# A change to a kernel

A Trainium2 kernel in raw Bass. Each change is traced through the code before it is run; then its result is given, and at the end why.

## The inputs

From the reference program:

~~~python
kernel_name = 'mk_rec_standalone_d1_rec_r8_4cb43b'
~~~

The reference program's inputs, by name, type and shape:

~~~text
r_inputs: float32 [2048, 51, 128]
L0_rec_gru_W: float32 [128, 384]
L0_rec_gru_U: float32 [128, 384]
L0_rec_gru_b: float32 [2, 384]
L0_rec_att_W1: float32 [512, 128]
L0_rec_att_b1: float32 [128]
L0_rec_att_W2: float32 [128, 64]
L0_rec_att_b2: float32 [64]
L0_rec_att_W3: float32 [64, 1]
L0_rec_att_b3: float32 [1]
L0_rec_au_Wu: float32 [128, 128]
L0_rec_au_bu: float32 [128]
L0_rec_au_Uu: float32 [128, 128]
L0_rec_au_Wr: float32 [128, 128]
L0_rec_au_br: float32 [128]
L0_rec_au_Ur: float32 [128, 128]
L0_rec_au_Wc: float32 [128, 128]
L0_rec_au_bc: float32 [128]
L0_rec_au_Uc: float32 [128, 128]
L0_rec_bn_gamma: float32 [256]
L0_rec_bn_beta: float32 [256]
L0_rec_bn_mean: float32 [256]
L0_rec_bn_var: float32 [256]
L0_rec_d_W1: float32 [256, 256]
L0_rec_d_b1: float32 [256]
L0_rec_d_W2: float32 [256, 128]
L0_rec_d_b2: float32 [128]
L0_rec_f_W: float32 [128, 1]
L0_rec_f_b: float32 [1]
~~~

## The kernel

This version passes the check below. Parts that the changes do not touch are left out, as marked.

~~~python
from contextlib import ExitStack
import concourse.bass as bass
from concourse import mybir
ALU = mybir.AluOpType
ACT = mybir.ActivationFunctionType
F32 = mybir.dt.float32
F16 = mybir.dt.float16
I32 = mybir.dt.int32
P = 128
H = P // 2
CH = 512
NC = 4
# ... lines 13 to 15 left out
NEWTON = 4
B_XH, B_A1, B_HH, B_R, B_A2, B_GHH, B_Z, B_GXH = range(8)
B_SCORE, B_GR, B_GU = B_R, B_R, B_Z
B_PAIR = (B_XH, B_A2)
B_R0, B_Z0, B_XH0 = (B_R, B_A2), (B_Z, B_GHH), (B_XH, B_HH)
# ... lines 21 to 27 stand in the diff
    at, out = 0, {}
    for name, n in widths:
        out[name] = slice(at, at + n)
        at += n
# ... lines 32 to 34 left out
PACK_ATT, N_ATT = columns([("W1b", P), ("W1c", P), ("W1a_W1d_W2", 2 * P + H), ("w3", 1),
                           ("b1", 1), ("b2", 1), ("b3", 1)])
PACK_REST, N_REST = columns([("gated", 6 * P), ("b_gated", 3), ("gamma", 2), ("beta", 2), ("mean", 2), ("var", 2),
                             ("D1", 4 * P), ("D2", 2 * P), ("F", 1), ("b_d1", 2), ("b_d2", 1), ("b_f", 1)])
def rec_kernel(nc, xs, pack_gru, pack_state, pack_att, pack_rest, out):
    T = xs.shape[0] - 1
    NB = xs.shape[2]
    assert NB == NC * CH and xs.shape[1] == P
    ITEMS = NC * T
    LAG = 10
    HIST = 3 * NC
    LOOP_LO = 4 * NC
    LOOP_HI = ITEMS - NC
    LAST = ITEMS + LAG + 1
# ... lines 49 to 61 left out
        return low in (FIRST_SCORED, LAST_SCORED) or (low % NC == SCORED % NC and NC <= low - SCORED < ITEMS - NC)
# ... lines 63 to 65 left out
        if isinstance(n, int) and n in (FIRST_SCORED, LAST_SCORED):
# ... lines 67 to 75 left out
    with ExitStack() as ctx:
        def sb(name, shape, dt=F32):
            return ctx.enter_context(nc.sbuf_tensor(name, shape, dt))
        def sem(name):
            return ctx.enter_context(nc.semaphore(name))
# ... lines 81 to 83 left out
        p_rest = sb("p_rest", [P, N_REST])
# ... lines 85 to 94 left out
        bn_t = sb("bn_t", [P, 6, 2])
        x32 = sb("x32", [P, NC, CH])
        x_hi = sb("x_hi", [P, NC, CH], F16)
        x_lo = sb("x_lo", [P, NC, CH], F16)
        h32 = sb("h32", [P, NC, CH])
        h_hi = sb("h_hi", [P, HIST, CH], F16)
        h_lo = sb("h_lo", [P, HIST, CH], F16)
        g32 = sb("g32", [P, NC, CH])
# ... lines 103 to 109 stand in the diff
        t = sb("t", [P, 2, CH])
        hc = sb("hc", [P, 2, CH])
        d = sb("d", [P, 2, CH])
        hn = sb("hn", [P, 2, CH])
        hn_hi = sb("hn_hi", [P, 2, CH], F16)
        hn_lo = sb("hn_lo", [P, 2, CH], F16)
        a1_hi = sb("a1_hi", [P, NC, CH], F16)
        a1_lo = sb("a1_lo", [P, NC, CH], F16)
        a2_hi = sb("a2_hi", [P, 2, CH], F16)
        a2_lo = sb("a2_lo", [P, 2, CH], F16)
        s_rows = sb("s_rows", [P, CH])
        score_rows = nc.dram_tensor("score_rows", (NC, CH), F32, kind="Internal").ap()
        gr = sb("gr", [P, 2, CH])
# ... lines 123 to 129 stand in the diff
        y1 = sb("y1", [P, 2, 2, CH])
        y2p = sb("y2p", [P, 2, CH])
        y2 = sb("y2", [P, 2, CH])
        y = c_news
        ps = ctx.enter_context(nc.psum_tensor("ps", [P, 8, CH], F32))
        gru_b = p_gru[:, PACK_GRU["b"]]
        b_h, b_hs = gru_b[:, 2:3], gru_b[:, 5:6]
        b_gated = p_rest[:, PACK_REST["b_gated"]]
        dw1 = p_rest[:, PACK_REST["D1"]]
        dw2 = p_rest[:, PACK_REST["D2"]].rearrange("p (k m) -> p k m", k=2)
        gru_landed, state_landed = sem("gru_landed"), sem("state_landed")
        att_landed, rest_landed = sem("att_landed"), sem("rest_landed")
        news_landed = [sem(f"news_landed{c}") for c in range(NC)]
        x_landed = [sem(f"x_landed{c}") for c in range(NC)]
        zeroed, warm = sem("zeroed"), sem("warm")
        prep = sem("prep")
        b_ready = sem("b_ready")
        gru_half, gru_split = sem("gru_half"), sem("gru_split")
        state_half, state_split = sem("state_half"), sem("state_split")
        att_half, att_split = sem("att_half"), sem("att_split")
        gated_half, gated_split = sem("gated_half"), sem("gated_split")
        bn_ready = sem("bn_ready")
        news_pe, c_ready = sem("news_pe"), sem("c_ready")
        xhi_ready, xlo_ready = sem("xhi_ready"), sem("xlo_ready")
        r_pe, hh_pe, z_pe, xh_pe = sem("r_pe"), sem("hh_pe"), sem("z_pe"), sem("xh_pe")
        r_ready, z_ready, hc_ready = sem("r_ready"), sem("z_ready"), sem("hc_ready")
        t1_ready, t2_ready = sem("t1_ready"), sem("t2_ready")
        d_ready, e_ready, h_ready = sem("d_ready"), sem("e_ready"), sem("h_ready")
        d_early = sem("d_early")
        hhi_ready, hlo_ready = sem("hhi_ready"), sem("hlo_ready")
        hn_ready, hnhi_ready, hnlo_ready = sem("hn_ready"), sem("hnhi_ready"), sem("hnlo_ready")
        a1_pe, a1p_ready, a1hi_ready, a1lo_ready = sem("a1_pe"), sem("a1p_ready"), sem("a1hi_ready"), sem("a1lo_ready")
        a2_pe, a2p_ready = [sem(f"a2_pe{p}") for p in range(2)], [sem(f"a2p_ready{p}") for p in range(2)]
        a2hi_ready, a2lo_ready = [sem(f"a2hi_ready{p}") for p in range(2)], [sem(f"a2lo_ready{p}") for p in range(2)]
        score_pe, s_ready = sem("score_pe"), sem("s_ready")
        rows_stored, score_landed = sem("rows_stored"), sem("score_landed")
        gr_pe, ghh_pe, gxh_pe, gu_pe = sem("gr_pe"), sem("ghh_pe"), sem("gxh_pe"), sem("gu_pe")
        gr_ready, gu_ready, gc_ready = sem("gr_ready"), sem("gu_ready"), sem("gc_ready")
# ... lines 168 to 176 stand in the diff
        block = ctx.enter_context(nc.Block())
        @block.sync
        def _(sp):
            def load_x(step, c):
                return sp.dma_start(x32[:, c, :], xs[step, :, c * CH:(c + 1) * CH])
            def load_news(c):
                sp.dma_start(news[:, c, :], xs[T, :, c * CH:(c + 1) * CH]).then_inc(news_landed[c], 16)
            sp.dma_start(p_gru[:, :], pack_gru).then_inc(gru_landed, 16)
# ... lines 185 to 187 left out
            sp.dma_start(p_state[:, :], pack_state).then_inc(state_landed, 16)
            sp.dma_start(p_att[:, :], pack_att).then_inc(att_landed, 16)
            load_news(0)
            load_news(1)
            def load_step(step, c):
                sp.wait_ge(xlo_ready, 4 * step + (c - 3))
                load_x(step, c).then_inc(x_landed[c], 16)
            def spread_scores(scored, used, stored):
                sp.wait_ge(s_ready, scored)
                if used is not None:
                    sp.wait_ge(gus_ready, used)
                sp.dma_start(score_rows[:, :], s_rows[0:P:P // NC, :]).then_inc(rows_stored, 16)
                sp.wait_ge(rows_stored, stored)
                sp.dma_start(score[:, :, :], score_rows.partition_broadcast(P)).then_inc(score_landed, 16)
# ... lines 202 to 207 left out
            sp.dma_start(p_rest[:, :], pack_rest).then_inc(rest_landed, 16)
# ... lines 209 to 213 left out
                    spread_scores(NC, None, 16)
            with sp.Fori(4, T) as step:
                for c in range(NC):
# ... lines 217 to 224 stand in the diff
        @block.gpsimd
        def _(pool):
            g = nc.gpsimd
            g.memset(hn_hi[:, 0, :], 0.0).then_inc(warm, 1)
            g.memset(ones[:, :], 1.0).then_inc(zeroed, 1)
            g.memset(g32[:, :, :], 0.0).then_inc(zeroed, 1)
            def state_news(item, count):
                c, k = item % NC, item % 2
                if isinstance(item, int) and item < NC:
                    pool.wait_ge(news_landed[c], 16)
                pool.wait_ge(h_ready, count)
                g.tensor_tensor(hn[:, k, :], h32[:, c, :], news[:, c, :], ALU.mult).then_inc(hn_ready, 1)
            def state_news_low(item, count):
                k = item % 2
                pool.wait_ge(hnhi_ready, count)
                g.tensor_tensor(hn_lo[:, k, :], hn[:, k, :], hn_hi[:, k, :], ALU.subtract).then_inc(hnlo_ready, 1)
            def state_low(item, count):
                c = item % NC
                pool.wait_ge(hhi_ready, count)
                g.tensor_tensor(h_lo[:, item % HIST, :], h32[:, c, :], h_hi[:, item % HIST, :], ALU.subtract).then_inc(hlo_ready, 1)
            def input_low(item, count):
                c = item % NC
                pool.wait_ge(xhi_ready, count)
                g.tensor_tensor(x_lo[:, c, :], x32[:, c, :], x_hi[:, c, :], ALU.subtract).then_inc(xlo_ready, 1)
            def split_state():
# ... lines 250 to 254 left out
                g.tensor_tensor(lo, p_state[:, :], hi, ALU.subtract).then_inc(state_split, 1)
            def early(low):
# ... lines 257 to 260 left out
                if has(low - LAG - 1):
                    gated_share(low - LAG - 1, low - LAG, 4 * NC)
                if has(low - 1):
# ... lines 264 to 273 stand in the diff
            split_state()
            def slot(s0, off):
                low = off + (s0 if isinstance(s0, int) else LOOP_LO)
                def at(lag):
                    return s0 + (off - lag + 1)
                def landed(lag):
                    return 4 * (s0 + (off - lag - (low - lag) % NC)) + 16
                if has(low - LAG - 4) and has(low - LAG - 4 + NC):
                    c = (low - LAG - 4) % NC
                    pool.wait_ge(ghi_ready, at(LAG + 4))
                    g.tensor_tensor(g_lo[:, c, :], g32[:, c, :], g_hi[:, c, :], ALU.subtract).then_inc(glo_ready, 1)
                if has(low - 1):
                    state_news(low - 1, at(1))
                if has(low - LAG - 1):
                    c, k = (low - LAG - 1) % NC, (low - LAG - 1) % 2
                    pool.wait_ge(gu_ready, at(LAG + 1))
                    pool.wait_ge(score_landed, landed(LAG + 1))
                    g.tensor_tensor(gus[:, k, :], gu[:, k, :], score[:, c, :], ALU.mult).then_inc(gus_ready, 1)
# ... lines 292 to 294 left out
                if has(low):
                    c, k = low % NC, low % 2
                    pool.wait_ge(hc_ready, at(0))
                    g.tensor_tensor(d[:, k, :], h32[:, c, :], hc[:, k, :], ALU.subtract).then_inc(d_ready, EARLY + 1 if low == EARLY else 1)
# ... lines 299 to 304 left out
            with pool.Fori(LOOP_LO, LOOP_HI, HIST) as s0:
                for off in range(HIST):
                    slot(s0, off)
            for s in range(LOOP_HI, ITEMS):
                slot(s - s % NC, s % NC)
            def gated_low(item):
                c = item % NC
                pool.wait_ge(ghi_ready, item + 1)
                g.tensor_tensor(g_lo[:, c, :], g32[:, c, :], g_hi[:, c, :], ALU.subtract).then_inc(glo_ready, 1)
            def late(low):
                item = low - LAG
                if low == ITEMS:
                    gated_low(item - 4)
                if low == ITEMS:
# ... lines 319 to 339 stand in the diff
        def _(act):
            a = nc.scalar
            a.dma_start(x32[:, 0, :], xs[0, :, 0:CH]).then_inc(x_landed[0], 16)
            act.wait_ge(zeroed, 1)
            a.activation(spare[:, :], ones[:, 0:1], ACT.Sigmoid)
            def reset_first(c):
                act.wait_ge(r_pe, c + 1)
                a.activation(r[:, c % 2, :], ps[:, B_R0[c % 2], :], ACT.Sigmoid, bias=b_zr[:, 1:2]).then_inc(r_ready, 1)
            def candidate_first(c):
                act.wait_ge(t2_ready, c + 1)
                a.activation(hc[:, c % 2, :], t[:, c % 2, :], ACT.Tanh, bias=b_h).then_inc(hc_ready, 1)
            def update_first(c):
                act.wait_ge(z_pe, c + 1)
                a.activation(ps[:, B_Z0[c % 2], :], ps[:, B_Z0[c % 2], :], ACT.Sigmoid, bias=b_keep[:, 0:1],
                             scale=-1.0).then_inc(z_ready, 1)
            def state_high(item, count):
                act.wait_ge(h_ready, count)
                a.activation(h_hi[:, item % HIST, :], h32[:, item % NC, :], ACT.Copy).then_inc(hhi_ready, 1)
            def state_news_high(item, count):
                act.wait_ge(hn_ready, count)
                a.activation(hn_hi[:, item % 2, :], hn[:, item % 2, :], ACT.Copy).then_inc(hnhi_ready, 1)
# ... lines 361 to 363 left out
            def news_part(c):
                act.wait_ge(news_pe, c + 1)
                a.activation(c_news[:, c, :], ps[:, B_NEWS[c], :], ACT.Identity,
                             bias=p_att[:, PACK_ATT["b1"]]).then_inc(c_ready, 1)
# ... lines 368 to 413 left out
            def relu_2(p, count):
                act.wait_ge(a2_pe[p], count)
                a.activation(ps[:, B_PAIR[p], :], ps[:, B_PAIR[p], :], ACT.Relu, bias=b_att2[:, 0:1],
                             scale=w3_col[:, 3:4]).then_inc(a2p_ready[p], NC)
# ... lines 418 to 420 left out
            def score_rows_of(count, stored, bank=B_SCORE):
# ... lines 422 to 424 left out
                a.activation(s_rows[:, :], ps[:, bank, :], ACT.Sigmoid,
                             bias=p_att[:, PACK_ATT["b3"]]).then_inc(s_ready, NC)
# ... lines 427 to 468 left out
            def slot(s0, off):
# ... lines 470 to 472 left out
                def late(lag):
                    return s0 + (off - lag + 1 - NC)
# ... lines 475 to 498 left out
                if has(low - LAG):
                    act.wait_ge(gu_pe, at(LAG))
                    a.activation(gu[:, (low - LAG) % 2, :], ps[:, B_GU, :], ACT.Sigmoid, bias=b_gated[:, 0:1]).then_inc(gu_ready, 1)
                if has(low + 3):
                    input_high(low + 3, 4 * (s0 + (off + 3 - (low + 3) % NC)) + 16, at(1))
                if has(low):
                    k = low % 2
                    act.wait_ge(t2_ready, at(0))
                    a.activation(hc[:, k, :], t[:, k, :], ACT.Tanh, bias=b_h).then_inc(hc_ready, 1)
                if has(low - LAG - 3) and has(low - LAG - 3 + NC):
                    c = (low - LAG - 3) % NC
                    act.wait_ge(g_ready, at(LAG + 3))
                    a.activation(g_hi[:, c, :], g32[:, c, :], ACT.Copy).then_inc(ghi_ready, 1)
                if has(low - LAG):
                    act.wait_ge(gr_pe, late(LAG))
                    a.activation(gr[:, (low - LAG) % 2, :], ps[:, B_GR, :], ACT.Sigmoid, bias=b_gated[:, 1:2]).then_inc(gr_ready, 1)
                if has(low):
                    act.wait_ge(z_pe, at(0))
                    a.activation(ps[:, B_Z, :], ps[:, B_Z, :], ACT.Sigmoid, bias=b_zr[:, 0:1]).then_inc(z_ready, 1)
            for s in range(NC, EARLY):
                early(s)
            for s in range(EARLY, LOOP_LO):
                slot(s - s % NC, s % NC)
            with act.Fori(LOOP_LO, LOOP_HI, HIST) as s0:
                for off in range(HIST):
                    slot(s0, off)
            b_d1, b_d2 = p_rest[:, PACK_REST["b_d1"]], p_rest[:, PACK_REST["b_d2"]]
# ... lines 526 to 532 stand in the diff
                    a.activation(y1p[:, c % 2, k, :], ps[:, B_D1[c][k], :], ACT.Identity,
                                 bias=b_d1[:, k:k + 1]).then_inc(y1p_ready, 1)
            def head_2(c):
                act.wait_ge(d2_pe, c + 1)
# ... lines 537 to 547 stand in the diff
                    score_rows_of(scored(low - 1), 4 * scored(low - 1) - 16, late_score_bank(low - 1))
                if pairs_of(low - 1):
                    relu_2(0, ITEMS)
                    high_2(0, ITEMS)
                act.wait_ge(gt2_ready, item - NC)
                a.activation(ps[:, gxh_bank(item - 1), :], gt[:, (item - 1) % 2, :], ACT.Tanh, bias=b_gated[:, 2:3]).then_inc(gc_ready, 1)
                if low == ITEMS:
                    state_high((ITEMS - 1) % HIST, ITEMS)
                if pairs_of(low - 1):
                    relu_2(1, ITEMS)
                    high_2(1, ITEMS)
                if has(low - 2):
                    relu_1_high(low - 2, low - 1)
                if low == ITEMS:
                    state_news_high(ITEMS - 1, ITEMS)
                if has(item):
# ... lines 564 to 594 stand in the diff
            head_2(1)
# ... lines 596 to 603 stand in the diff
            v = nc.vector
            def split(lo, src, half, ready):
                n = src.shape[1] // P
                hi_part = w_hi[:, lo:lo + n, :].rearrange("p k m -> p (k m)")
                lo_part = w_lo[:, lo:lo + n, :].rearrange("p k m -> p (k m)")
                v.tensor_copy(hi_part, src).then_inc(half, 1)
                dve.wait_ge(half, 1)
                v.tensor_tensor(lo_part, src, hi_part, ALU.subtract).then_inc(ready, 1)
            def split_gated_low(k):
# ... lines 613 to 615 left out
                v.tensor_tensor(lo, p_rest[:, PACK_REST["gated"]][:, 3 * k * P:(3 * k + 3) * P], hi, ALU.subtract).then_inc(gated_split, 1)
# ... lines 617 to 620 left out
            def prepare_att_1():
                w1a, w1b, w1c = att_w[:, 0:P], p_att[:, PACK_ATT["W1b"]], p_att[:, PACK_ATT["W1c"]]
                dve.wait_ge(att_landed, 16)
                v.tensor_tensor(w1_news[:, :], w1b, w1c, ALU.add).then_inc(prep, 1)
                v.tensor_tensor(w1a, w1a, w1b, ALU.subtract).then_inc(prep, 1)
# ... lines 626 to 662 left out
            def gated_state(item, count):
                dve.wait_ge(ge_ready, count)
                v.tensor_tensor(g32[:, item % NC, :], g32[:, item % NC, :], ps[:, gxh_bank(item), :], ALU.add).then_inc(g_ready, 1)
            var, scale, shift, u, root = bn_t[:, 0, :], bn_t[:, 4, :], bn_t[:, 5, :], bn_t[:, 1, :], bn_t[:, 2, :]
            def bn_guess():
                v.tensor_scalar(var, p_rest[:, PACK_REST["var"]], BN_EPS, None, ALU.add).then_inc(bn_ready, 1)
                dve.wait_ge(bn_ready, 1)
                v.tensor_scalar(u.bitcast(I32), var.bitcast(I32), 1, None, ALU.logical_shift_right).then_inc(bn_ready, 1)
                dve.wait_ge(bn_ready, 2)
                v.tensor_scalar(root.bitcast(I32), u.bitcast(I32), -1, RSQRT_MAGIC, ALU.mult, ALU.add).then_inc(bn_ready, 1)
            def bn_newton(i):
                dve.wait_ge(bn_ready, 4 * i + 3)
                v.tensor_tensor(u, root, root, ALU.mult).then_inc(bn_ready, 1)
                dve.wait_ge(bn_ready, 4 * i + 4)
                v.tensor_tensor(u, u, var, ALU.mult).then_inc(bn_ready, 1)
                dve.wait_ge(bn_ready, 4 * i + 5)
                v.tensor_scalar(u, u, -0.5, 1.5, ALU.mult, ALU.add).then_inc(bn_ready, 1)
                dve.wait_ge(bn_ready, 4 * i + 6)
                v.tensor_tensor(root, root, u, ALU.mult).then_inc(bn_ready, 1)
            def bn_fold():
                dve.wait_ge(bn_ready, 4 * NEWTON + 3)
                v.tensor_tensor(scale, root, p_rest[:, PACK_REST["gamma"]], ALU.mult).then_inc(bn_ready, 1)
                dve.wait_ge(bn_ready, 4 * NEWTON + 4)
# ... lines 686 to 695 stand in the diff
                    low_2(0, paired(low - 1))
                dve.wait_ge(hh_pe, low - NC + 1)
                dve.wait_ge(r_ready, low + 1)
                v.scalar_tensor_tensor(out=t[:, k, :], in0=ps[:, B_HH, :], scalar=b_hs,
                                       in1=r[:, k, :], op0=ALU.add, op1=ALU.mult).then_inc(t1_ready, NC + 1 if low == NC else 1)
# ... lines 701 to 711 left out
                v.tensor_tensor(t[:, k, :], t[:, k, :], ps[:, B_XH, :], ALU.add).then_inc(t2_ready, 1)
                attention_1_low(item, item + 1)
                dve.wait_ge(hc_ready, low + 1)
                v.tensor_tensor(d[:, k, :], h32[:, low % NC, :], ps[:, B_HC, :], ALU.subtract).then_inc(d_early, 1)
# ... lines 716 to 728 left out
            def slot(s0, off):
# ... lines 730 to 732 left out
                def late(lag):
                    return s0 + (off - lag + 1 - NC)
                if pairs_of(low - 1):
                    low_2(0, paired(s0 + (off - 1)))
# ... lines 737 to 740 left out
                if pairs_of(low - 1):
                    low_2(1, paired(s0 + (off - 1)))
                if has(low):
                    k = low % 2
                    dve.wait_ge(hh_pe, late(0))
                    dve.wait_ge(r_ready, at(0))
                    v.scalar_tensor_tensor(out=t[:, k, :], in0=ps[:, B_HH, :], scalar=b_hs,
                                           in1=r[:, k, :], op0=ALU.add, op1=ALU.mult).then_inc(t1_ready, 1)
                if has(low - LAG - 1):
                    gated_step(low - LAG - 1, at(LAG + 1))
                if has(low):
                    k = low % 2
                    dve.wait_ge(t1_ready, at(0))
                    dve.wait_ge(xh_pe, at(0))
                    v.tensor_tensor(t[:, k, :], t[:, k, :], ps[:, B_XH, :], ALU.add).then_inc(t2_ready, 1)
                if has(low - LAG - 1):
# ... lines 757 to 762 stand in the diff
                    dve.wait_ge(gr_ready, late(LAG))
                    v.tensor_tensor(gt[:, k, :], gr[:, k, :], ps[:, B_GHH, :], ALU.mult).then_inc(gt1_ready, 1)
                if has(low):
                    dve.wait_ge(d_ready, at(0))
                    dve.wait_ge(z_ready, at(0))
                    v.tensor_tensor(ps[:, B_Z, :], d[:, low % 2, :], ps[:, B_Z, :], ALU.mult).then_inc(e_ready, 1)
                if has(low - LAG):
                    k = (low - LAG) % 2
                    dve.wait_ge(gxh_pe, at(LAG))
                    dve.wait_ge(gt1_ready, late(LAG))
                    v.tensor_tensor(gt[:, k, :], gt[:, k, :], ps[:, B_GXH, :], ALU.add).then_inc(gt2_ready, 1)
                if has(low):
                    dve.wait_ge(e_ready, at(0))
                    v.tensor_tensor(h32[:, low % NC, :], hc[:, low % 2, :], ps[:, B_Z, :], ALU.add).then_inc(h_ready, 1)
            dve.wait_ge(gru_landed, 16)
            v.tensor_tensor(b_zr[:, :], gru_b[:, 0:2], gru_b[:, 3:5], ALU.add).then_inc(b_ready, 1)
            split(W_Z, p_gru[:, PACK_GRU["W"]], gru_half, gru_split)
            dve.wait_ge(b_ready, 1)
            v.tensor_scalar(b_keep[:, :], b_zr[:, 0:1], -1.0, None, ALU.mult).then_inc(b_ready, 1)
# ... lines 782 to 818 left out
                slot(s - s % NC, s % NC)
            with dve.Fori(LOOP_LO, LOOP_HI, HIST) as s0:
                for off in range(HIST):
# ... lines 822 to 832 stand in the diff
                    dve.wait_ge(d2_pe, c - 1)
                v.scalar_tensor_tensor(out=y1[:, c % 2, k, :], in0=y1p[:, c % 2, k, :], scalar=LEAKY,
                                       in1=y1p[:, c % 2, k, :], op0=ALU.mult, op1=ALU.max).then_inc(y1_ready, 1)
            def head_2(c):
                dve.wait_ge(y2p_ready, c + 1)
                if c >= 2:
# ... lines 839 to 854 stand in the diff
                    attention_1_news(low - 2, low - 1)
                gated_difference(item - 1, item)
                if pairs_of(low - 1):
# ... lines 858 to 866 stand in the diff
                    k = item % 2
# ... lines 868 to 875 stand in the diff
                    v.tensor_tensor(gt[:, k, :], gt[:, k, :], ps[:, gxh_bank(item), :], ALU.add).then_inc(gt2_ready, 1)
                if low == ITEMS:
# ... lines 878 to 889 stand in the diff
            for k in range(2):
                head_1(2, k)
            head_2(1)
            for k in range(2):
                head_1(3, k)
            head_2(2)
            head_2(3)
        @block.tensor
        def _(pe):
            m = nc.tensor
            def split_product(bank, w, hi, lo, start, stop):
                m.matmul(ps[:, bank, :], w_hi[:, w, :], hi, start=start, stop=False)
                m.matmul(ps[:, bank, :], w_hi[:, w, :], lo, start=False, stop=False)
                return m.matmul(ps[:, bank, :], w_lo[:, w, :], hi, start=False, stop=stop)
            def news_part(c):
# ... lines 905 to 910 left out
                m.matmul(ps[:, B_NEWS[c], :], w1_news[:, :], news[:, c, :], start=True, stop=True).then_inc(news_pe, 1)
# ... lines 912 to 951 left out
            def scores(count, bank=B_SCORE):
                for p in range(2):
                    pe.wait_ge(a2lo_ready[p], count)
                for part in (a2_hi, a2_lo):
                    for p in range(2):
                        done = m.matmul(ps[p * H:(p + 1) * H, bank, :], w3_pair[:, :], part[:, p, :],
                                        start=part is a2_hi, stop=part is a2_lo)
                done.then_inc(score_pe, NC)
            def attention_2(p):
                done = None
                for w, a1 in ((w_hi, a1_hi), (w_lo, a1_hi), (w_hi, a1_lo)):
                    for k in range(2):
                        done = m.matmul(ps[k * H:(k + 1) * H, B_PAIR[p], :], w[:, A_2, 0:H], a1[:, 2 * p + k, :],
# ... lines 965 to 1036 left out
            def slot(s0, off):
# ... lines 1038 to 1040 left out
                def late(lag):
                    return s0 + (off - lag + 1 - NC)
# ... lines 1043 to 1099 left out
                if score_of(low):
                    if gated:
                        pe.wait_ge(gr_ready, late(LAG))
                    elif gru:
                        pe.wait_ge(r_ready, at(0))
                    scores(scored(s0 + off))
                if pairs_of(low):
# ... lines 1107 to 1110 left out
                    pe.wait_ge(a2lo_ready[1], paired(s0 + (off - NC)))
# ... lines 1112 to 1118 left out
                slot(s - s % NC, s % NC)
            with pe.Fori(LOOP_LO, LOOP_HI, HIST) as s0:
                for off in range(HIST):
                    slot(s0, off)
# ... lines 1123 to 1142 stand in the diff
                elif c == 1:
                    pe.wait_ge(g_ready, ITEMS - 1)
                else:
                    pe.wait_ge(y2p_ready, c - 1)
                bank = B_D2[c % 2]
                pe.wait_ge(y1_ready, 2 * c + 2)
                m.matmul(ps[:, bank, :], dw2[:, 0, :], y1[:, c % 2, 0, :], start=True, stop=False)
                m.matmul(ps[:, bank, :], dw2[:, 1, :], y1[:, c % 2, 1, :], start=False, stop=True).then_inc(d2_pe, 1)
# ... lines 1151 to 1160 stand in the diff
            def late(low):
                item = low - LAG
                hg = (h_hi[:, item % HIST, :], h_lo[:, item % HIST, :])
                gg = (g_hi[:, item % NC, :], g_lo[:, item % NC, :])
                if has(low - 2):
                    pe.wait_ge(a1lo_ready, low - 2)
                    attention_1(low - 2, low - 1)
                if low == ITEMS:
                    pe.wait_ge(h_ready, ITEMS)
                else:
                    pe.wait_ge(gu_ready, item)
                split_product(B_GU, GW_U, *hg, start=True, stop=False)
                pe.wait_ge(glo_ready, item - NC + 1)
                split_product(B_GU, GU_U, *gg, start=False, stop=True).then_inc(gu_pe, 1)
                pe.wait_ge(gr_ready, item - NC)
                if score_of(low - 1) and late_score_bank(low - 1) == B_GR:
                    pe.wait_ge(s_ready, scored(low - 1))
                split_product(B_GR, GW_R, *hg, start=True, stop=False)
                split_product(B_GR, GU_R, *gg, start=False, stop=True).then_inc(gr_pe, 1)
                if low == ITEMS + LAG - 2:
                    head_1_state(0)
                pe.wait_ge(gt1_ready, item - NC)
                split_product(B_GHH, GU_C, *gg, start=True, stop=True).then_inc(ghh_pe, 1)
                if low == ITEMS:
                    pe.wait_ge(g_ready, item)
                elif low == ITEMS + 1:
                    pe.wait_ge(t1_ready, ITEMS)
                else:
                    pe.wait_ge(g_ready, item - 1)
                split_product(gxh_bank(item), GW_C, *hg, start=True, stop=True).then_inc(gxh_pe, 1)
                if score_of(low):
                    if late_score_bank(low) == B_GR:
                        pe.wait_ge(gr_ready, item - NC + 1)
                    else:
                        pe.wait_ge(a1lo_ready, ITEMS)
                    scores(scored(low), late_score_bank(low))
                if pairs_of(low):
                    pe.wait_ge(a1lo_ready, low - 1)
# ... lines 1199 to 1204 stand in the diff
                late(s)
            head_1_news(1)
            head_1_state(1)
            head_2(0)
            head_1_news(2)
            head_1_state(2)
            head_1_news(3)
            head_out(0)
            head_2(1)
# ... lines 1214 to 1221 stand in the diff
    import concourse.bacc as bacc
    from concourse.bass_utils import run_bass_kernel_spmd
    w = {k[len("L0_rec_"):]: np.asarray(v) for k, v in inputs.items() if k != "r_inputs"}
    x = np.asarray(inputs["r_inputs"])
    def column(v):
        return v.reshape(-1, P).T
# ... lines 1228 to 1257 left out
~~~

## The check

Each version is built for the chip and then run in the instruction-level simulator with its race detector on. The run must end, and the outputs must be finite and agree with the reference within bounds. A version can fail by a data race, a semaphore race, a deadlock, NaN or inf, wrong values, a read of memory that it has not written, or a refusal by the build. The simulator fills memory that was never written with NaN and refuses most reads of bytes that still belong to an earlier tile.

## Change 1, to the kernel above

~~~diff
--- before.py
+++ after.py
@@ -21,7 +21,8 @@
 B_NEWS = (B_GXH, B_A1, B_XH, B_A2)
 B_HC = B_GHH
 B_D1 = ((B_XH, B_A2), (B_Z, B_GHH), (B_XH, B_A2), (B_Z, B_GHH))
-B_D2, B_F = (B_A1, B_GXH), B_R
+B_D2, B_F = (B_A1, B_GXH), (B_R, B_HH)
+B_SHIFT = B_XH
 W_Z, W_R, W_H, U_Z, U_R, U_H, A_HS, A_HN, A_2, GW_U, GW_R, GW_C, GU_U, GU_R, GU_C = range(15)
 NW = 15
 def columns(widths):
@@ -103,7 +104,8 @@
         g_hi = sb("g_hi", [P, NC, CH], F16)
         g_lo = sb("g_lo", [P, NC, CH], F16)
         news = sb("news", [P, NC, CH])
-        news_bn = sb("news_bn", [P, NC, CH])
+        w_d1 = sb("w_d1", [P, 4 * P])
+        b_d1 = sb("b_d1", [P, 2])
         c_news = sb("c_news", [P, NC, CH])
         score = sb("score", [P, NC, CH])
         r = sb("r", [P, 2, CH])
@@ -123,7 +125,7 @@
         gu = sb("gu", [P, 2, CH])
         gt = sb("gt", [P, 2, CH])
         gus = sb("gus", [P, 2, CH])
-        g_bn, g_bn_hi, g_bn_lo = x32, g_hi, g_lo
+        last_score = h32
         news_hi, news_lo = x_hi, x_lo
         d1_hi, d1_lo = (w[:, W_Z:W_Z + 4, :].rearrange("p k m -> p (k m)") for w in (w_hi, w_lo))
         y1p = sb("y1p", [P, 2, 2, CH])
@@ -168,9 +170,9 @@
         gt1_ready, gt2_ready, gus_ready = sem("gt1_ready"), sem("gt2_ready"), sem("gus_ready")
         gd_ready, ge_ready, g_ready = sem("gd_ready"), sem("ge_ready"), sem("g_ready")
         ghi_ready, glo_ready = sem("ghi_ready"), sem("glo_ready")
-        gbn_ready, gbnhi_ready, gbnlo_ready = sem("gbn_ready"), sem("gbnhi_ready"), sem("gbnlo_ready")
-        nbn_ready, nbnhi_ready, nbnlo_ready = sem("nbn_ready"), sem("nbnhi_ready"), sem("nbnlo_ready")
-        d1_half, d1_split = sem("d1_half"), sem("d1_split")
+        newshi_ready, newslo_ready = sem("newshi_ready"), sem("newslo_ready")
+        d1_scaled, d1_half, d1_split = sem("d1_scaled"), sem("d1_half"), sem("d1_split")
+        shift_pe, b1_ready = sem("shift_pe"), sem("b1_ready")
         d1_pe, y1p_ready, y1_ready = sem("d1_pe"), sem("y1p_ready"), sem("y1_ready")
         d2_pe, y2p_ready, y2_ready = sem("d2_pe"), sem("y2p_ready"), sem("y2_ready")
         f_pe, y_ready, y_stored = sem("f_pe"), sem("y_ready"), sem("y_stored")
@@ -217,8 +219,14 @@
                     load_step(step, c)
                     if c == 2:
                         spread_scores(4 * step - 8, NC * (step - 3), 16 * step - 32)
-            for step in range(T, T + 3):
+            for step in range(T, T + 2):
                 spread_scores(4 * step - 8, 4 * step - 12, 16 * step - 32)
+            sp.wait_ge(s_ready, ITEMS)
+            sp.wait_ge(score_landed, 16 * (T - 1))
+            sp.dma_start(score_rows[:, :], s_rows[0:P:P // NC, :]).then_inc(rows_stored, 16)
+            sp.wait_ge(rows_stored, 16 * T)
+            sp.wait_ge(hlo_ready, ITEMS)
+            sp.dma_start(last_score[:, :, :], score_rows.partition_broadcast(P)).then_inc(score_landed, 16)
             sp.wait_ge(y_ready, NC)
             sp.dma_start(out, y[0:1, :, :].rearrange("p c n -> p (c n)")).then_inc(y_stored, 16)
             sp.wait_ge(y_stored, 16)
@@ -264,10 +272,10 @@
                     state_news(low - 1, low)
                     state_low(low - 1, low)
                     state_news_low(low - 1, low)
-            def gated_share(item, count, landed):
+            def gated_share(item, count, landed, rows=score):
                 pool.wait_ge(gu_ready, count)
                 pool.wait_ge(score_landed, landed)
-                g.tensor_tensor(gus[:, item % 2, :], gu[:, item % 2, :], score[:, item % NC, :], ALU.mult).then_inc(gus_ready, 1)
+                g.tensor_tensor(gus[:, item % 2, :], gu[:, item % 2, :], rows[:, item % NC, :], ALU.mult).then_inc(gus_ready, 1)
             pool.wait_ge(xlo_ready, LOW_DVE)
             for c in range(LOW_DVE, NC):
                 input_low(c, c + 1)
@@ -319,21 +327,20 @@
                     state_news(ITEMS - 1, ITEMS)
                 if item >= ITEMS - LAG + 2:
                     pool.wait_ge(ge_ready, item - 2)
-                gated_share(item - 1, item, 16 * ((item - 1) // NC + 1))
+                gated_share(item - 1, item, 16 * ((item - 1) // NC + 1), score if item - 1 < ITEMS - NC else last_score)
                 if low == ITEMS:
                     state_news_low(ITEMS - 1, ITEMS)
                     state_low(ITEMS - 1, ITEMS)
                     gated_low(item - 3)
-                elif item - 3 < ITEMS - NC:
+                elif item - 3 < ITEMS - 2:
                     gated_low(item - 3)
-                if low == ITEMS + 1:
+                if ITEMS <= low < ITEMS + NC:
+                    c = low - ITEMS
+                    pool.wait_ge(newshi_ready, c + 1)
+                    g.tensor_tensor(news_lo[:, c, :], news[:, c, :], news_hi[:, c, :], ALU.subtract).then_inc(newslo_ready, 1)
+                if low == ITEMS + NC:
                     pool.wait_ge(d1_half, 1)
-                    g.tensor_tensor(d1_lo, dw1, d1_hi, ALU.subtract).then_inc(d1_split, 1)
-                if ITEMS + 3 <= low < ITEMS + 3 + NC:
-                    c = low - ITEMS - 3
-                    pool.wait_ge(nbn_ready, c + 1)
-                    pool.wait_ge(nbnhi_ready, c + 1)
-                    g.tensor_tensor(news_lo[:, c, :], news_bn[:, c, :], news_hi[:, c, :], ALU.subtract).then_inc(nbnlo_ready, 1)
+                    g.tensor_tensor(d1_lo, w_d1[:, :], d1_hi, ALU.subtract).then_inc(d1_split, 1)
             for s in range(ITEMS, LAST):
                 late(s)
         @block.scalar
@@ -526,7 +533,6 @@
             b_f = p_rest[0:1, PACK_REST["b_f"]]
             for s in range(LOOP_HI, ITEMS):
                 slot(s - s % NC, s % NC)
-            scale, shift = bn_t[:, 4, :], bn_t[:, 5, :]
             def head_1(c):
                 for k in range(2):
                     act.wait_ge(d1_pe, 2 * c + k + 1)
@@ -537,11 +543,10 @@
                 a.activation(y2p[:, c % 2, :], ps[:, B_D2[c % 2], :], ACT.Identity, bias=b_d2).then_inc(y2p_ready, 1)
             def head_out(c):
                 act.wait_ge(f_pe, c + 1)
-                a.activation(y[0:1, c, :], ps[0:1, B_F, :], ACT.Sigmoid, bias=b_f).then_inc(y_ready, 1)
-            def normalized_high(c):
-                act.wait_ge(g_ready, ITEMS - NC + c + 1)
-                a.activation(g_bn_hi[:, c, :], g32[:, c, :], ACT.Identity, bias=shift[:, 0:1],
-                             scale=scale[:, 0:1]).then_inc(gbnhi_ready, 1)
+                a.activation(y[0:1, c, :], ps[0:1, B_F[c % 2], :], ACT.Sigmoid, bias=b_f).then_inc(y_ready, 1)
+            def gated_high(item):
+                act.wait_ge(g_ready, item + 1)
+                a.activation(g_hi[:, item % NC, :], g32[:, item % NC, :], ACT.Copy).then_inc(ghi_ready, 1)
             def late(low):
                 item = low - LAG
                 if score_of(low - 1):
@@ -564,31 +569,29 @@
                     act.wait_ge(gu_pe, item + 1)
                     act.wait_ge(gus_ready, item - 1)
                     a.activation(gu[:, item % 2, :], ps[:, B_GU, :], ACT.Sigmoid, bias=b_gated[:, 0:1]).then_inc(gu_ready, 1)
-                for high_item in ((item - 3, item - 2) if low == ITEMS else (item - 2,)):
-                    if high_item < ITEMS - NC:
-                        c = high_item % NC
-                        act.wait_ge(g_ready, high_item + 1)
-                        a.activation(g_hi[:, c, :], g32[:, c, :], ACT.Copy).then_inc(ghi_ready, 1)
+                if low == ITEMS:
+                    gated_high(item - 3)
+                if item - 2 < ITEMS - 2:
+                    gated_high(item - 2)
                 if has(item):
                     act.wait_ge(gr_pe, item - NC + 1)
                     a.activation(gr[:, item % 2, :], ps[:, B_GR, :], ACT.Sigmoid, bias=b_gated[:, 1:2]).then_inc(gr_ready, 1)
-                if low == ITEMS:
-                    act.wait_ge(z_pe, ITEMS)
-                    a.activation(d1_hi, dw1, ACT.Copy).then_inc(d1_half, 1)
-                if ITEMS + 2 <= low < ITEMS + 2 + NC:
-                    c = low - ITEMS - 2
+                if ITEMS <= low < ITEMS + NC:
+                    c = low - ITEMS
                     if c == 0:
-                        act.wait_ge(bn_ready, 4 * NEWTON + 6)
-                    a.activation(news_hi[:, c, :], news[:, c, :], ACT.Identity, bias=shift[:, 1:2],
-                                 scale=scale[:, 1:2]).then_inc(nbnhi_ready, 1)
-                if ITEMS <= item + 3:
-                    normalized_high(item + 3 - ITEMS) if item + 3 < ITEMS + NC - 1 else None
+                        act.wait_ge(z_pe, ITEMS)
+                    a.activation(news_hi[:, c, :], news[:, c, :], ACT.Copy).then_inc(newshi_ready, 1)
+                if low == ITEMS + NC:
+                    act.wait_ge(d1_scaled, 2)
+                    a.activation(d1_hi, w_d1[:, :], ACT.Copy).then_inc(d1_half, 1)
             for s in range(ITEMS, ITEMS + LAG):
                 late(s)
+            gated_high(ITEMS - 2)
+            act.wait_ge(b1_ready, 1)
             head_1(0)
             late(ITEMS + LAG)
             head_1(1)
-            normalized_high(3)
+            gated_high(ITEMS - 1)
             head_2(0)
             head_1(2)
             head_out(0)
@@ -596,8 +599,8 @@
             head_1(3)
             head_2(2)
             head_out(1)
+            head_2(3)
             head_out(2)
-            head_2(3)
             head_out(3)
         @block.vector
         def _(dve):
@@ -686,10 +689,13 @@
                 v.tensor_tensor(u, p_rest[:, PACK_REST["mean"]], scale, ALU.mult).then_inc(bn_ready, 1)
                 dve.wait_ge(bn_ready, 4 * NEWTON + 5)
                 v.tensor_tensor(shift, p_rest[:, PACK_REST["beta"]], u, ALU.subtract).then_inc(bn_ready, 1)
-            def bn_news(c):
-                dve.wait_ge(bn_ready, 4 * NEWTON + 6)
-                v.tensor_scalar(news_bn[:, c, :], news[:, c, :], scale[:, 1:2], shift[:, 1:2],
-                                ALU.mult, ALU.add).then_inc(nbn_ready, 1)
+            def scale_d1(k):
+                dve.wait_ge(bn_ready, 4 * NEWTON + 4)
+                half = slice(2 * k * P, 2 * (k + 1) * P)
+                v.tensor_scalar(w_d1[:, half], dw1[:, half], scale[:, k:k + 1], None, ALU.mult).then_inc(d1_scaled, 1)
+            def shift_bias():
+                dve.wait_ge(shift_pe, 1)
+                v.tensor_tensor(b_d1[:, :], p_rest[:, PACK_REST["b_d1"]], ps[:, B_SHIFT, 0:2], ALU.add).then_inc(b1_ready, 1)
             def early(low):
                 k = low % 2
                 if pairs_of(low - 1):
@@ -757,6 +763,11 @@
                     gated_state(low - LAG - 1, at(LAG + 1))
                 if has(low - 2):
                     attention_1_low(low - 2, at(2))
+                if isinstance(s0, int) and low == LOOP_HI:
+                    dve.wait_ge(rest_landed, 16)
+                    bn_guess()
+                if isinstance(s0, int) and low > LOOP_HI:
+                    bn_newton(low - LOOP_HI - 1)
                 if has(low - LAG):
                     k = (low - LAG) % 2
                     dve.wait_ge(ghh_pe, late(LAG))
@@ -822,11 +833,6 @@
                     slot(s0, off)
             for s in range(LOOP_HI, ITEMS):
                 slot(s - s % NC, s % NC)
-                if s == LOOP_HI:
-                    dve.wait_ge(rest_landed, 16)
-                    bn_guess()
-                else:
-                    bn_newton(s - LOOP_HI - 1)
             def head_1(c, k):
                 dve.wait_ge(y1p_ready, 2 * c + k + 1)
                 if c >= 2:
@@ -839,16 +845,11 @@
                     dve.wait_ge(f_pe, c - 1)
                 v.scalar_tensor_tensor(out=y2[:, c % 2, :], in0=y2p[:, c % 2, :], scalar=LEAKY,
                                        in1=y2p[:, c % 2, :], op0=ALU.mult, op1=ALU.max).then_inc(y2_ready, 1)
-            def normalized(c):
-                v.tensor_scalar(g_bn[:, c, :], g32[:, c, :], scale[:, 0:1], shift[:, 0:1],
-                                ALU.mult, ALU.add).then_inc(gbn_ready, 1)
-            def normalized_low(c):
-                dve.wait_ge(gbn_ready, c + 1)
-                dve.wait_ge(gbnhi_ready, c + 1)
-                v.tensor_tensor(g_bn_lo[:, c, :], g_bn[:, c, :], g_bn_hi[:, c, :], ALU.subtract).then_inc(gbnlo_ready, 1)
+            def gated_low(item):
+                dve.wait_ge(ghi_ready, item + 1)
+                v.tensor_tensor(g_lo[:, item % NC, :], g32[:, item % NC, :], g_hi[:, item % NC, :], ALU.subtract).then_inc(glo_ready, 1)
             def late(low):
                 item = low - LAG
-                done = item - 1 - (ITEMS - NC)
                 if pairs_of(low - 1):
                     low_2(0, ITEMS)
                 if has(low - 2):
@@ -858,9 +859,6 @@
                     low_2(1, ITEMS)
                 gated_step(item - 1, item)
                 gated_state(item - 1, item)
-                if done >= 0:
-                    dve.wait_ge(g_ready, item)
-                    normalized(done)
                 if has(low - 2):
                     attention_1_low(low - 2, low - 1)
                 if has(item):
@@ -868,8 +866,6 @@
                     dve.wait_ge(ghh_pe, item - NC + 1)
                     dve.wait_ge(gr_ready, item - NC + 1)
                     v.tensor_tensor(gt[:, k, :], gr[:, k, :], ps[:, B_GHH, :], ALU.mult).then_inc(gt1_ready, 1)
-                if done >= 0:
-                    normalized_low(done)
                 if has(item):
                     dve.wait_ge(gxh_pe, item + 1)
                     dve.wait_ge(gt1_ready, item - NC + 1)
@@ -878,12 +874,17 @@
                     bn_newton(NEWTON - 1)
                 if low == ITEMS + 1:
                     bn_fold()
-                if ITEMS + 2 <= low < ITEMS + 2 + NC:
-                    bn_news(low - ITEMS - 2)
-            for s in range(ITEMS, LAST):
+                if low in (ITEMS + 2, ITEMS + 3):
+                    scale_d1(low - ITEMS - 2)
+                if low == ITEMS + 4:
+                    shift_bias()
+            for s in range(ITEMS, ITEMS + LAG):
                 late(s)
+            gated_low(ITEMS - 2)
             for k in range(2):
                 head_1(0, k)
+            late(ITEMS + LAG)
+            gated_low(ITEMS - 1)
             for k in range(2):
                 head_1(1, k)
             head_2(0)
@@ -1123,20 +1124,20 @@
             def head_1_news(c):
                 if c == 0:
                     pe.wait_ge(d1_split, 1)
-                    pe.wait_ge(a2lo_ready[0], ITEMS)
                     pe.wait_ge(a2lo_ready[1], ITEMS)
+                    pe.wait_ge(b1_ready, 1)
                 elif c == 1:
                     pe.wait_ge(gu_ready, ITEMS)
                     pe.wait_ge(gt1_ready, ITEMS - NC)
                 else:
                     pe.wait_ge(y1p_ready, 2 * (c - 2) + 2)
-                pe.wait_ge(nbnlo_ready, c + 1)
+                pe.wait_ge(newslo_ready, c + 1)
                 for k in range(2):
                     split_product(B_D1[c][k], W_Z + 2 + k, news_hi[:, c, :], news_lo[:, c, :], start=True, stop=False)
             def head_1_state(c):
-                pe.wait_ge(gbnlo_ready, c + 1)
+                pe.wait_ge(glo_ready, ITEMS - NC + c + 1)
                 for k in range(2):
-                    split_product(B_D1[c][k], W_Z + k, g_bn_hi[:, c, :], g_bn_lo[:, c, :], start=False, stop=True).then_inc(d1_pe, 1)
+                    split_product(B_D1[c][k], W_Z + k, g_hi[:, c, :], g_lo[:, c, :], start=False, stop=True).then_inc(d1_pe, 1)
             def head_2(c):
                 if c == 0:
                     pe.wait_ge(s_ready, ITEMS)
@@ -1151,10 +1152,12 @@
             def head_out(c):
                 if c == 0:
                     pe.wait_ge(gr_ready, ITEMS - NC)
+                elif c == 1:
+                    pe.wait_ge(g_ready, ITEMS)
                 else:
-                    pe.wait_ge(y_ready, c)
+                    pe.wait_ge(y_ready, c - 1)
                 pe.wait_ge(y2_ready, c + 1)
-                m.matmul(ps[0:1, B_F, :], p_rest[:, PACK_REST["F"]], y2[:, c % 2, :],
+                m.matmul(ps[0:1, B_F[c % 2], :], p_rest[:, PACK_REST["F"]], y2[:, c % 2, :],
                          start=True, stop=True).then_inc(f_pe, 1)
             for s in range(LOOP_HI, ITEMS):
                 slot(s - s % NC, s % NC)
@@ -1199,6 +1202,14 @@
                     attention_2(0)
                     pe.wait_ge(a2lo_ready[1], paired(low - NC))
                     attention_2(1)
+                if low == ITEMS + 3:
+                    pe.wait_ge(bn_ready, 4 * NEWTON + 6)
+                    pe.wait_ge(a2lo_ready[0], ITEMS)
+                    for k in range(2):
+                        for part in range(2):
+                            done = m.matmul(ps[:, B_SHIFT, k:k + 1], dw1[:, (2 * part + k) * P:(2 * part + k + 1) * P],
+                                            bn_t[:, 5, part:part + 1], start=part == 0, stop=part == 1)
+                    done.then_inc(shift_pe, 1)
                 if low == ITEMS + LAG - 4:
                     head_1_news(0)
             for s in range(ITEMS, ITEMS + LAG):
@@ -1214,8 +1225,8 @@
             head_1_state(3)
             head_2(2)
             head_out(1)
+            head_2(3)
             head_out(2)
-            head_2(3)
             head_out(3)
 def kernel(**inputs):
     import numpy as np
~~~

### Trace

**1. The hunks in order.**
- Constants: `B_F` becomes the pair `(B_R, B_HH)`, and `B_SHIFT = B_XH`.
- SBUF: `news_bn` goes. `w_d1` [P, 4P] and an outer `b_d1` [P, 2] arrive. `last_score` aliases `h32`, and the `g_bn*` aliases go.
- Semaphores: the gbn/nbn sets go. `newshi/newslo_ready`, `d1_scaled`, `shift_pe` and `b1_ready` arrive.
- SP: the last score spread goes to `h32`.
- Pool: `gated_share` takes `rows`, `gated_low` now reaches item ITEMS-3, and `news_lo` and `d1_lo` move.
- ACT: `gated_high` replaces `normalized_high`, `news_hi` and `d1_hi` move, and the head order changes.
- DVE: `scale_d1`, `shift_bias` and its own `gated_low` for ITEMS-2 and ITEMS-1 are added. The batch-norm steps move into `slot`.
- PE: shift matmuls are added, head waits change, and `head_2(3)` comes before `head_out(2)`.

**2. Folding algebra.** `scale_d1(k)` covers columns 2kP to 2(k+1)P, which are blocks 2k and 2k+1. The head uses blocks `W_Z + k` for the state and `W_Z + 2 + k` for the news, so part 0 takes scale column 0 and part 1 takes column 1. The shift product uses block `2 * part + k` with `bn_t[:, 5, part:part + 1]`. That is consistent.

**3. Shift matmuls.** Each column k opens with `start=part == 0`. The Trainium skill's PSUM page says that a first-matmul flag clears the bank's written bits but not its data. Column 0 is complete when column 1 opens, so its sum survives. The bank is B_XH, also B_PAIR[0], and `pe.wait_ge(a2lo_ready[0], ITEMS)` covers the last pair's readers. The next user, `head_1_news(0)`, waits `b1_ready` 1, which follows the DVE read. No conflict remains on that bank from the printed lines.

**4. `h32` as score buffer.** SP waits `hlo_ready` ITEMS before the broadcast. Pool issues `state_news(ITEMS-1)` before `state_low(ITEMS-1)`, and each core keeps its own order. `state_high` precedes it through `hhi_ready`. `score_rows` is rewritten only after `score_landed` 16(T-1). Shares for items ITEMS-4 to ITEMS-1 wait 16T and use `last_score`. Any `h32` read in left-out lines cannot be judged.

**5. Output banks.** `head_out(1)` writes B_HH after `g_ready` ITEMS, past every `gated_state`. `head_out(2)` waits `y_ready` 1 and `head_out(3)` waits 2, so each bank's previous reader is done. `head_2(3)` on PE needs `y2p_ready` 2, which ACT gives before its `head_out(1)`. No cycle appears here.

**6. Who supplies the bias to ACT?** DVE writes the outer `b_d1` in `shift_bias`. The ACT function still holds the unchanged line `b_d1, b_d2 = p_rest[:, PACK_REST["b_d1"]], p_rest[:, PACK_REST["b_d2"]]`. That makes `b_d1` local to the ACT function, so `head_1`'s `bias=b_d1[:, k:k + 1]` reads the unshifted packed bias. The wait on `b1_ready` guards a buffer that ACT never reads. The product D1ᵀ·shift is missing from every y1p. The values are wrong whenever beta - mean·scale is not zero; the input draw is not printed.

**7. Who increments `glo_ready` at the tail?** Pool increments it for items up to ITEMS-3: at `low = ITEMS+10`, item = ITEMS and `item - 3 < ITEMS - 2` holds. DVE increments it in `gated_low(ITEMS - 2)`, after its lates through ITEMS+9, and in `gated_low(ITEMS - 1)`. PE waits `glo_ready, ITEMS - NC + c + 1`: ITEMS-3, ITEMS-2, ITEMS-1 and ITEMS for c = 0 to 3.

The question is whether DVE's first increment is ordered after Pool's last.
- Pool's last: `late(ITEMS+10)` runs `gated_share(ITEMS-1)`, then waits `ghi_ready` ITEMS-2, subtracts and increments.
- DVE's first: it waits only `ghi_ready, item + 1` = ITEMS-1. ACT gives that in `gated_high(ITEMS - 2)`, which needs `g_ready` ITEMS-1 from DVE's `late(ITEMS+9)`.
- That DVE late consumes Pool's share of item ITEMS-2, issued in Pool's `late(ITEMS+9)`. It needs nothing from Pool's `late(ITEMS+10)`.

No printed edge runs from Pool's `gated_low(ITEMS-3)` to DVE's `gated_low(ITEMS-2)`. With Pool still in `gated_share(ITEMS-1)`, the count can be ITEMS-3 from items 0 to ITEMS-4. DVE's increment then makes it ITEMS-2.

**8. What that count releases.** `head_1_state(1)` waits ITEMS-2 and reads `g_lo[:, 1, :]`, the slot of item ITEMS-3. Released by DVE's increment, it reads a slot that Pool has not yet written for that item. Either engine's increment can meet the wait.

Could an earlier PE wait close it? `head_1_news(1)` waits `gu_ready` ITEMS, `gt1_ready` ITEMS-NC and `newslo_ready` 2. `newslo_ready` 2 comes from Pool at ITEMS+1, far earlier. None covers Pool's last `gated_low`.

The `xlo_ready` code shows the contrast: two engines increment it there, and Pool first runs `pool.wait_ge(xlo_ready, LOW_DVE)`. DVE's `gated_low` has no such wait.

**9. The c = 0 wait.** ITEMS-3 needs Pool's `gated_low(ITEMS-4)`, issued in `late(ITEMS+9)` after `gated_share(ITEMS-2)`. The share's semaphore fires before that low part is done, so DVE's chain does not cover it either. The same ambiguity therefore reaches the count ITEMS-3.

**10. Remaining places.** `news_hi` overwrites `x_hi` after `z_pe` ITEMS. `d1_hi` follows on ACT after `d1_scaled` 2, and `d1_lo` waits `d1_half`. In `slot`, `bn_guess` at LOOP_HI and `bn_newton` 0 to 2 at the next three items keep the former counts, and `bn_newton(NEWTON - 1)` stays in `late`. Operand memories are legal: the Pool operations use SBUF only, and the DVE bias add has a single PSUM input.

**11. Weighing.** Two faults stand. The unordered increments of `glo_ready` exist in the program's ordering whatever the inputs, and should be reported while the simulator runs with its detector on. The shadowed `b_d1` shows only in the final comparison, and only if the shift is not zero. The semaphore race is therefore the forecast first failure, with wrong values as the runner-up.

Verdict before the run: it fails with a semaphore race (chance of passing: 5 in 100).

### Result

The version failed with a semaphore race.

~~~text
SemaphoreRace: PE (I-4787) waits for semaphore $177 glo_ready >= 198, which can be met by Pool (I-712) (incremented it to 198) and also by DVE (I-2739) (incremented it to 199): on hardware the wait may pass after either.
~~~

## Trying a fix

Steps 7 and 8 found this: with ITEMS 200, `head_1_state(1)` waits 198, Pool's last increment; DVE's `gated_low(ITEMS - 2)` brings 199 unordered. DVE must wait for count `item`, as `LOW_DVE` does for `xlo_ready`. Step 6's shadowed `b_d1` is mended too.

~~~diff
--- before.py
+++ after.py
@@ -530,5 +530,5 @@
                 for off in range(HIST):
                     slot(s0, off)
-            b_d1, b_d2 = p_rest[:, PACK_REST["b_d1"]], p_rest[:, PACK_REST["b_d2"]]
+            b_d2 = p_rest[:, PACK_REST["b_d2"]]
             b_f = p_rest[0:1, PACK_REST["b_f"]]
             for s in range(LOOP_HI, ITEMS):
@@ -847,4 +847,5 @@
                                        in1=y2p[:, c % 2, :], op0=ALU.mult, op1=ALU.max).then_inc(y2_ready, 1)
             def gated_low(item):
+                dve.wait_ge(glo_ready, item)
                 dve.wait_ge(ghi_ready, item + 1)
                 v.tensor_tensor(g_lo[:, item % NC, :], g32[:, item % NC, :], g_hi[:, item % NC, :], ALU.subtract).then_inc(glo_ready, 1)
~~~

DVE's increments to 199 and 200 now follow Pool's 198, so PE's counts 197 and 198 belong to Pool alone. Pool's last low part needs only DVE work up to `late(ITEMS + 9)`, so the wait closes no cycle. ACT's `head_1` now reads the shifted `b_d1` behind `b1_ready`. The remaining risk lies in left-out lines, such as `gxh_bank` against `B_SHIFT`, and in a race that the first report hid. Chance of passing: 80 in 100.

The patched version passed the check.

The run confirms the two edits together; the patched version was not run on a chip. The wait cures the race by ordering the increments. DVE now starts `head_1(0, k)` only after Pool's last low part, which gives up that overlap; the second call's wait repeats DVE's own increment. No run tested the `b_d1` edit alone. That `LOW_DVE` orders two engines is a guess at left-out DVE lines.

## Why change 1 failed

The rule, from the message: one wait value must not be reachable by either of two unordered increments without the other. An increment beyond the counted ones is safe once it is ordered after them, which DVE's wait supplies, or after the wait itself.

Before the change, DVE alone in `normalized_low` incremented `gbnlo_ready`, and the printed `glo_ready` increments were all Pool's. A run on a chip can go wrong in the same way: the architecture page of the Trainium skill says engines run in parallel and synchronize only through semaphores (not run).

The trace in hindsight. Steps 7 and 8 decided it.

Step 9 is false: "The same ambiguity therefore reaches the count ITEMS-3." `head_1_state(0)` sits in PE's `late` at ITEMS+8, before that pass increments `gxh_pe` for item ITEMS-2. DVE waits `gxh_pe, item + 1` for that item before its `gated_low(ITEMS - 2)`, so DVE's increment follows the c = 0 wait. For the same reason that step's clause "so DVE's chain does not cover it either" is false: the c = 0 wait needs Pool's `gated_low(ITEMS-4)`, and DVE's chain passes through that wait.

Step 8's claim that two engines increment `xlo_ready` rests on left-out DVE lines.

Step 6's second fault is real in the code, and the patched version drops the local `b_d1`; its wrong values were not run. The failing run settles only the semaphore race. Step 4's doubt about hidden `h32` reads is left to the patched version, which keeps that alias and passed.

To carry over. When a change lets a second engine increment an existing counting semaphore, check for every wait on it that each increment the wait does not count is ordered after the counted ones or after the wait, for instance by a signal that the waiting engine gives only after the wait.
